# A change to a kernel

A Trainium2 kernel in raw Bass. Each change is traced through the code before it is run; then its result is given, and at the end why.

## The inputs

The reference program's inputs, by name, type and shape:

~~~text
x: float32 [16, 256, 512]
ctx_1024: float32 [16, 256, 512]
L0_attn_norm_w: float32 [512]
L0_attn_Wq: float32 [512, 512]
L0_attn_Wk: float32 [512, 512]
L0_attn_Wv: float32 [512, 512]
L0_attn_Wbeta: float32 [8, 512]
L0_attn_bbeta: float32 [8]
L0_attn_Wig: float32 [8, 512]
L0_attn_big: float32 [8]
L0_attn_Wog: float32 [8, 512]
L0_attn_bog: float32 [8]
L0_attn_Wout: float32 [512, 512]
L0_attn_bout: float32 [512]
L0_ffn_gamma: float32 [512]
L0_ffn_beta: float32 [512]
L0_ffn_gate_w: float32 [8, 512]
L0_ffn_w1: float32 [8, 512, 2048]
L0_ffn_b1: float32 [8, 2048]
L0_ffn_w2: float32 [8, 2048, 512]
L0_ffn_b2: float32 [8, 512]
~~~

## The kernel

This version passes the check below. Parts that the changes do not touch are left out, as marked.

~~~python
import math
from contextlib import ExitStack
import numpy as np
import concourse.bass as bass
from concourse import mybir
F32 = mybir.dt.float32
F32R = mybir.dt.float32r
ALU = mybir.AluOpType
ACT = mybir.ActivationFunctionType
P = 128
B, L, D = 16, 256, 512
NH, DH = 8, 64
HALF = DH // 2
NT = L // P
KC = D // P
WARM_UP = 13
E, F = 8, 2048
NM = 4
# ... lines 19 to 21 left out
SLAB = F // SC
# ... lines 23 to 25 left out
DW = P + L
RMS_EPS, LN_EPS = 1e-6, 1e-5
DECAY, THETA = 0.9, 10000.0
SBUF_FROM = 16512
class Step:
    def __init__(self, n, i=None, stride=1):
        self.n, self.i, self.stride = n, i, stride
    def __add__(self, k):
        return Step(self.n + k, self.i, self.stride)
    def __sub__(self, k):
        return self + (-k)
    def within(self, count):
        return 0 <= self.n < count
    def after(self, per, done=0):
        at = self.n * per + done
        return at if self.i is None else self.i * (self.stride * per) + at
    def pair(self, per, done=0):
        at = self.n // 2 * per + done
        return at if self.i is None else self.i * per + at
    @property
    def index(self):
        return self.after(1)
    @property
    def odd(self):
        return self.n % 2
# ... lines 51 to 59 left out
def layer_program(nc, scope, x, xT, ctx_in, norm_w, wT, wgT, bg, woutT, bout, gamma, beta, w1, b1, w2, b2,
# ... lines 61 to 66 left out
    T = NM * P
    home, top = {}, [SBUF_FROM]
    def sb(name, shape, dt=F32):
        home[name] = top[0]
        top[0] += -(-math.prod(shape[1:]) * 4 // 32) * 32
        return over(name, shape, dt, home[name])
    def over(name, shape, dt, at):
        return nc.alloc_sbuf_tensor_at(name, shape, dt, offset=at)
    def bank(name, cols=512):
# ... lines 76 to 84 left out
    bout_all = sb("bout_all", [P, 1, D])
# ... lines 86 to 95 left out
    xb = [xb_both[:, p * NT:(p + 1) * NT, :] for p in range(2)]
# ... lines 97 to 103 left out
    f_all = sb("f_all", [P, NH, DW])
    decays = sb("decays", [P, NH, DW])
    rot = sb("rot", [P, 2 * NT, 2 * D])
    rot_a, rot_b = [rot[:, j, :] for j in range(NT)], [rot[:, NT + j, :] for j in range(NT)]
    v_sb = [sb(f"v{p}", [P, NT, D]) for p in range(2)]
    qkT = sb("qkT", [P, 2, KC, L])
    qT, kT = qkT[:, 0], qkT[:, 1]
    probs = sb("probs", [P, 4, DW])
    yT_hi = sb("yT_hi", [P, KC, L], F32R)
    yT_lo = sb("yT_lo", [P, KC, L], F32R)
    ctx_parts = sb("ctx_parts", [P, 2 * NT, D], F32R)
    ctx_hi, ctx_lo = ctx_parts[:, 0:NT, :], ctx_parts[:, NT:2 * NT, :]
    res = sb("res", [P, NT, D])
# ... lines 117 to 139 left out
    turn = [bank(f"turn{n}") for n in range(2)]
    qk_ps = bank("qk_ps", 1024)
    v_ps = bank("v_ps")
    s_ps = bank("s_ps")
    y_ps = bank("y_ps")
    gate_ps = bank("gate_ps")
# ... lines 146 to 150 left out
    sumsq_done, rms_pre, rms_done = sem("sumsq_done"), sem("rms_pre"), sem("rms_done")
    rms_stored, rms_in, rope_scaled = sem("rms_stored"), sem("rms_in"), sem("rope_scaled")
    xb_done, xT_in = sem("xb_done"), sem("xT_in")
# ... lines 154 to 156 left out
    gates_turned, gates_tok = sem("gates_turned"), sem("gates_tok")
    f_stored, f_in, f_cleared, decay_done = sem("f_stored"), sem("f_in"), sem("f_cleared"), sem("decay_done")
    v_mm, qk_mm, v_done, rope_done = sem("v_mm"), sem("qk_mm"), sem("v_done"), sem("rope_done")
    rot_done, qo_done = sem("rot_done"), sem("qo_done")
    qk_turned, qkT_done = sem("qk_turned"), sem("qkT_done")
    s_mm, probs_done = sem("s_mm"), sem("probs_done")
    y_mm, y_hi_done, y_lo_done = sem("y_mm"), sem("y_hi_done"), sem("y_lo_done")
    out_mm, res_done, stats_done = sem("out_mm"), sem("res_done"), sem("stats_done")
# ... lines 165 to 168 left out
    ctx_hi_done, ctx_lo_done, mem_grown = sem("ctx_hi_done"), sem("ctx_lo_done"), sem("mem_grown")
    u_done, stats2_done, x2_done, x2_stored = sem("u_done"), sem("stats2_done"), sem("x2_done"), sem("x2_stored")
    CONSTS = 7
    W_GATES = KC
# ... lines 173 to 185 stand in the diff
        with eng.Fori(0, (B - 4) // 2) as i:
            for n in (2, 3):
                body(Step(n, i, 2))
        for n in range(B - 2, B + 2):
            body(Step(n))
# ... lines 191 to 198 left out
    e_minus_half = sb("minus_half_b", [P, NM])
    e_ln_eps = sb("ln_eps_b", [P, NM])
    gamma_sb = sb("gamma_sb", [P, KC])
    beta_sb = sb("beta_sb", [P, KC])
    b1_cols = sb("b1_cols", [P, E * FC])
    def later(name, at, cols=SLAB, k=KC, dt=F32R):
# ... lines 205 to 219 stand in the diff
    w2_hi = [later("w2_hi0", home["wqkv_hi"] + 2 * half), later("w2_hi1", home["wout_hi"])]
    w2_lo = [later("w2_lo0", home["wqkv_lo"] + 2 * half), later("w2_lo1", home["wout_lo"])]
    e_stats = [sb(f"stats_b{n}", [P, NM, 6]) for n in range(2)]
    e_mean_var = [sb(f"mean_var_b{n}", [P, NM, 2]) for n in range(2)]
# ... lines 224 to 230 stand in the diff
    w2_in = [sem(f"w2_in{s}") for s in range(2)]
    w1_hi_done, w1_lo_done = sem("w1_hi_done"), sem("w1_lo_done")
# ... lines 233 to 241 left out
    xnT_hi_done, xnT_lo_done = sem("xnT_hi_done"), sem("xnT_lo_done")
# ... lines 243 to 246 left out
    def late(e, c):
        return e.i is None and e.n == E - 1 and c >= FC - CS
# ... lines 249 to 254 left out
    with nc.Block() as block:
        @block.sync
        def _(sp):
            def load_x(b):
                if b.n >= 2:
                    sp.wait_ge(xb_done, (b - 2).after(1, 1))
                sp.dma_start(x_sb[b.odd][:], x[b.index].rearrange("(j p) d -> p j d", p=P)).then_inc(x_in[b.odd], 16)
# ... lines 262 to 268 left out
            for g in range(3):
                sp.dma_start(wg_raw[:, :, g * NH:(g + 1) * NH], wgT[g].rearrange("(k p) n -> p k n", p=P)).then_inc(const_in, 16)
                sp.dma_start(gate_bias[g * NH:(g + 1) * NH, :], bg[g].rearrange("(n a) -> n a", a=1)).then_inc(const_in, 16)
# ... lines 272 to 298 left out
            def body(b):
                if (b + 1).within(B):
                    spread_rms(b + 1)
                if (b + 2).within(B):
                    load_x(b + 2)
                    load_xT(b + 2)
                if b.within(B):
                    if b.n >= 2:
                        sp.wait_ge(u_done, (b - 2).after(NT, NT))
                    sp.dma_start(c_sb[b.odd][:], ctx_in[b.index].rearrange("(j p) d -> p j d", p=P)).then_inc(ctx_loaded[b.odd], 16)
                if (b - 2).within(B):
                    sp.wait_ge(x2_done, (b - 2).after(NT, NT))
                    two = (b - 2).index * NT
                    sp.dma_start(x2_dram[bass.ds(two, NT)].rearrange("j p d -> p j d"), res[:]).then_inc(x2_stored, 16)
                if (b + 1).within(B):
                    spread_f(b + 1)
# ... lines 315 to 322 left out
            def load_w1(e, s):
                sp.dma_start(w1_raw[s % 2][:], w1[e.index].rearrange("(k p) f -> p k f", p=P)[:, :, s * SLAB:(s + 1) * SLAB])\
                    .then_inc(w1_in[s % 2], 16)
            def load_w2(e, s):
                sp.dma_start(w2_raw[s % 2][:], w2[e.index].rearrange("(s c p) d -> s p c d", p=P, c=CS)[s])\
                    .then_inc(w2_in[s % 2], 16)
            def load_tokens(e):
                sp.dma_start(x2[:], x2_view[e.index]).then_inc(x2_in, 16)
            def load_b2(e):
                sp.dma_start(b2_all[:, 0, :], b2[e.index].partition_broadcast(P)).then_inc(b2_in, 16)
            def store(e):
                sp.wait_ge(out_done, e.after(NM, NM))
# ... lines 335 to 346 left out
            for n in range(0, 2):
                body(Step(n))
            with sp.Fori(0, (B - 4) // 2) as i:
# ... lines 350 to 373 stand in the diff
                expert(Step(0, i), True)
            expert(Step(E - 1), False)
            last = Step(E - 1)
            for m in range(NM):
                sp.wait_ge(out_done, last.after(NM, m + 1))
                sp.dma_start(out_view[last.index, :, m, :], e_res[:, m, :]).then_inc(out_stored, 16)
            sp.wait_ge(out_stored, 16 * (E - 1 + NM))
        @block.scalar
        def _(act):
            def square_x(b):
                act.wait_ge(x_in[b.odd], b.pair(16, 16))
                if b.n >= 1:
                    act.wait_ge(rms_pre, (b - 1).after(1, 1))
                    act.wait_ge(sumsq_done, (b - 1).after(NT, NT))
                for j in range(NT):
                    if j >= 1:
                        act.wait_ge(sumsq_done, b.after(NT, j))
                    act.activation(squares[:], x_sb[b.odd][:, j, :], ACT.Square, scale=float(D) ** -0.5,
                                   accum_out=sumsq[:, j:j + 1]).then_inc(sumsq_done, 1)
            def x_high(b):
                act.wait_ge(xT_in, b.after(16, 16))
                if b.n >= 2:
                    act.wait_ge(qk_mm, (b - 2).after(NT, NT))
                act.activation(xT_hi[b.odd], xT_raw[:], ACT.Copy).then_inc(xT_hi_done, 1)
            def scale_rope(b):
# ... lines 399 to 403 left out
                for j in range(NT):
                    act.activation(rope_x[:, j, :], rope_sb[:, j, :], ACT.Copy,
                                   scale=rms[:, b.odd, j:j + 1]).then_inc(rope_scaled, 1)
# ... lines 407 to 431 left out
            def gate(b):
                act.wait_ge(gates_summed, b.after(1, 1))
                if b.n >= 1:
                    act.wait_ge(f_stored, (b - 1).after(16, 16))
                    act.wait_ge(decay_done, (b - 1).after(NH, NH))
                    act.wait_ge(gates_turned, (b - 1).after(1, 1))
                act.activation(gates[:], gates_sum[:], ACT.Sigmoid, bias=gate_bias[:]).then_inc(gates_done, 1)
            def keep_qkT(b, j):
                if b.n == 0 and j == 0:
                    act.wait_ge(w_lo, W_OUT)
                if b.n >= 1 and j == 0:
                    act.wait_ge(s_mm, (b - 1).after(NH, NH))
                for n, dst in enumerate((qT, kT)):
                    act.wait_ge(qk_turned, b.after(2 * NT, 2 * j + n + 1))
                    act.activation(dst[:, :, j * P:(j + 1) * P], turn[n][:].rearrange("p (k t) -> p k t", k=KC),
                                   ACT.Copy).then_inc(qkT_done, 1)
            def square_ctx(b):
                act.wait_ge(ctx_loaded[b.odd], b.pair(16, 16))
# ... lines 450 to 455 left out
                act.activation(ctx_hi, c_sb[b.odd][:], ACT.Copy).then_inc(ctx_hi_done, 1)
            def grow_memory(b):
                for j in range(NT):
# ... lines 459 to 461 left out
                    act.activation(c_sb[b.odd][:, j, :], memory(b)[j], ACT.Identity, bias=one[:],
                                   scale=grow[:, j:j + 1]).then_inc(mem_grown, 1)
            def scale_x2(b):
                act.wait_ge(shift_done, b.after(1, 1))
                for j in range(NT):
                    act.activation(res[:, j, :], res[:, j, :], ACT.Identity, bias=shift[:, j:j + 1],
                                   scale=rstd[:, j:j + 1]).then_inc(x2_done, 1)
            def body(b):
                if (b - 1).within(B) and b.n <= B - 1:
                    keep_qkT(b - 1, 1)
                if (b + 1).within(B) and b.n >= 0:
                    x_high(b + 1)
# ... lines 474 to 494 stand in the diff
                    keep_qkT(b, 0)
                if (b + 1).within(B):
                    gate_low(b + 1)
                    gate(b + 1)
                if b.n == -1:
                    scale_rope(b + 1)
                    for n in (0, 1):
# ... lines 502 to 511 stand in the diff
                    scale_rope(b + 1)
            def split_w1(e, s):
                e, s = slab(e, s)
                act.wait_ge(w1_in[s % 2], e.after(16 * SC // 2, 16 * (s // 2 + 1)))
                if e.i is None and e.n == 0 and s < 2:
                    act.wait_ge(qk_mm, NT * B)
                else:
                    act.wait_ge(up_mm, e.after(FC, CS * (s - 1)))
                act.activation(w1_hi[s % 2][:], w1_raw[s % 2][:], ACT.Copy).then_inc(w1_hi_done, 1)
            def split_w2(e, s):
                e, s = slab(e, s)
                act.wait_ge(w2_in[s % 2], e.after(16 * SC // 2, 16 * (s // 2 + 1)))
                if e.i is None and e.n == 0 and s < 2:
                    if s == 1:
                        act.wait_ge(out_mm, NT * B)
                else:
                    act.wait_ge(down_mm, e.after(FC, CS * (s - 1)))
                act.activation(w2_hi[s % 2][:], w2_raw[s % 2][:], ACT.Copy).then_inc(w2_hi_done, 1)
            def token_high(e, k):
                act.wait_ge(xn_turned, e.after(KC, k + 1))
                act.activation(turn[k % 2][:], turn[k % 2][:], ACT.Identity, bias=beta_sb[:, k:k + 1],
                               scale=gamma_sb[:, k:k + 1]).then_inc(xnT_done, 1)
                act.wait_ge(xnT_done, e.after(KC, k + 1))
                act.activation(xnT_hi[e.odd][:, k, :], turn[k % 2][:], ACT.Copy).then_inc(xnT_hi_done, 1)
            def expert_normalize(e, n):
                src, dst = ((x2, xn), (e_res, e_res))[n]
                act.wait_ge(e_shift_done[n], e.after(1, 1))
# ... lines 539 to 545 stand in the diff
            def gelu(e, c):
                act.wait_ge(up_mm, e.after(FC, c + 1))
                act.activation(up_ps[c % 2][:], up_ps[c % 2][:], ACT.Gelu,
# ... lines 549 to 556 stand in the diff
                    if c % CS == 1 and (more or c // CS + 1 < SC):
                        split_w2(e, c // CS + 1)
                    if c == 3 and e.n >= 1:
                        expert_normalize(e - 1, 1)
                    if c == 9 and more:
                        expert_normalize(e + 1, 0)
# ... lines 563 to 567 left out
        def _(pool):
# ... lines 569 to 586 left out
            def rms_scale(b):
                pool.wait_ge(sumsq_done, b.after(NT, NT))
                if b.n >= 2:
                    pool.wait_ge(rope_scaled, (b - 2).after(NT, NT))
                    pool.wait_ge(gates_tok, (b - 2).after(NT + 1, NT + 1))
                    pool.wait_ge(rms_stored, (b - 2).after(32, 32))
                scale = rms[:, b.odd, :]
                pool.tensor_tensor(scale, sumsq[:], rms_eps[:], ALU.add).then_inc(rms_pre, 1)
# ... lines 595 to 599 left out
            def norm_scale(b):
# ... lines 601 to 607 left out
                pool.tensor_tensor(rstd[:], mean_var[1][:, :, 1], shift[:], ALU.add).then_inc(var_eps, 1)
# ... lines 609 to 614 left out
            def context_low(b):
# ... lines 616 to 618 left out
                pool.tensor_tensor(ctx_lo, c_sb[b.odd][:], ctx_hi.bitcast(F32), ALU.subtract).then_inc(ctx_lo_done, 1)
            def rotate(b, j):
                pool.wait_ge(rope_done, b.after(NT, j + 1))
                a = rot_a[j]
                pool.tensor_tensor(a, a, rot_b[j], ALU.add).then_inc(rot_done, 1)
# ... lines 624 to 627 left out
            def residual(b):
                pool.wait_ge(x_in[b.odd], b.pair(16, 16))
                if b.n == 0:
                    pool.wait_ge(tables_in, 16 * 3)
                if b.n >= 2:
                    pool.wait_ge(res_done, (b - 2).after(NT, NT))
                pool.tensor_tensor(xb[b.odd][:], x_sb[b.odd][:], bout_all[:].broadcast_to([P, NT, D]), ALU.add).then_inc(xb_done, 1)
            def body(b):
                if (b + 1).within(B):
                    if b.n == -1:
                        x_low(b + 1)
                    rms_scale(b + 1)
                    if b.n >= 0:
                        x_low(b + 1)
                if (b - 2).within(B):
                    norm_scale(b - 2)
                if (b - 1).within(B):
                    context_low(b - 1)
                if b.n == B:
# ... lines 647 to 658 stand in the diff
                pool.tensor_tensor(e_rstd[n][:], e_mean_var[n][:, :, 1], e_ln_eps[:], ALU.add).then_inc(e_var_eps[n], 1)
                pool.tensor_tensor(e_shift[n][:], e_mean_var[n][:, :, 0], minus_one[:], ALU.mult).then_inc(e_minus_mean[n], 1)
                pool.wait_ge(e_var_eps[n], e.after(1, 1))
                pool.tensor_tensor(e_rstd[n][:], e_rstd[n][:], e_minus_half[:], ALU.pow).then_inc(e_rstd_done[n], 1)
                pool.wait_ge(e_minus_mean[n], e.after(1, 1))
                pool.wait_ge(e_rstd_done[n], e.after(1, 1))
                pool.tensor_tensor(e_shift[n][:], e_shift[n][:], e_rstd[n][:], ALU.mult).then_inc(e_shift_done[n], 1)
            def add_b2(e):
                pool.wait_ge(x2_in, e.after(16, 16))
                pool.wait_ge(b2_in, e.after(16, 16))
                pool.wait_ge(xn_done, e.after(NM, NM))
                if e.n >= 1:
                    pool.wait_ge(e_res_done, e.after(NM, 0))
                else:
                    pool.wait_ge(u_done, NT * B)
                pool.tensor_tensor(x2b[:], x2[:], b2_all[:].broadcast_to([P, NM, D]), ALU.add).then_inc(x2b_half, 1)
                pool.wait_ge(x2b_half, e.after(1, 1))
                pool.tensor_tensor(x2b[:], x2b[:], x2[:], ALU.add).then_inc(x2b_done, 1)
            def first_w1_low():
                pool.wait_ge(w1_hi_done, 1)
                pool.tensor_tensor(w1_lo[0], w1_raw[0], w1_hi[0].bitcast(F32), ALU.subtract).then_inc(w1_lo_done, 1)
            def split_w2(e, s):
                e, s = slab(e, s)
                pool.wait_ge(w2_hi_done, e.after(SC, s + 1))
                pool.tensor_tensor(w2_lo[s % 2][:], w2_raw[s % 2][:], w2_hi[s % 2][:].bitcast(F32), ALU.subtract)\
                    .then_inc(w2_lo_done, 1)
# ... lines 685 to 704 left out
            last = Step(E - 1)
# ... lines 706 to 712 left out
        def _(dve):
# ... lines 714 to 735 left out
            def token_gates(b):
# ... lines 737 to 742 left out
                for j in range(NT):
                    dve.tensor_scalar(g_tok[:, j, :], tok[:, j, NH:2 * NH], rms[:, b.odd, j:j + 1], float(DH) ** -0.5,
                                      ALU.mult, ALU.mult).then_inc(gates_tok, 1)
                dve.tensor_copy(o_tok[:, b.odd], tok[:, :, 2 * NH:NG]).then_inc(gates_tok, 1)
            def clear_f(b):
# ... lines 748 to 750 left out
                dve.memset(f_all[:, :, P:P + 1], 0.0).then_inc(f_cleared, 1)
            def scan(b, n):
                dve.wait_ge(f_cleared, b.after(1, 1))
                if b.n >= 1:
                    dve.wait_ge(probs_done, (b - 1).after(NH, n + 1))
                dve.tensor_tensor_scan(decays[:, n, :], f_all[:, n, :], diag[:], 0.0, ALU.mult, ALU.add).then_inc(decay_done, 1)
            def gate_v(b, j):
                dve.wait_ge(v_mm, b.after(NT, j + 1))
                dve.wait_ge(gates_tok, b.after(NT + 1, NT + 1))
                if b.n >= 2 and j == 0:
                    dve.wait_ge(y_mm, (b - 2).after(KC, KC))
                dve.tensor_tensor(v_sb[b.odd][:, j, :].rearrange("p (h d) -> p h d", h=NH),
                                  v_ps[:].rearrange("p (h d) -> p h d", h=NH),
                                  g_tok[:, j, :].unsqueeze(2).broadcast_to([P, NH, DH]), ALU.mult).then_inc(v_done, 1)
            def rope_parts(b, j):
                dve.wait_ge(qk_mm, b.after(NT, j + 1))
                dve.wait_ge(rope_scaled, b.after(NT, j + 1))
                if b.n >= 1:
                    dve.wait_ge(qk_turned, (b - 1).after(2 * NT, 2 * NT))
# ... lines 770 to 777 left out
            def weigh(b, n):
                dve.wait_ge(s_mm, b.after(NH, n + 1))
                dve.wait_ge(decay_done, b.after(NH, n + 1))
                if n >= 4:
                    dve.wait_ge(y_mm, b.after(KC, (n - 4) // 2 + 1))
                elif b.n >= 1:
                    dve.wait_ge(y_mm, (b - 1).after(KC, (n + 4) // 2 + 1))
                dve.tensor_tensor(probs[:, n % 4, :], score_banks(b)[n % 2][:, 0:DW], decays[:, n, :], ALU.mult).then_inc(probs_done, 1)
            def y_low(b, c):
# ... lines 787 to 799 stand in the diff
                    dve.wait_ge(eps_scaled, (b - 1).after(2, 1))
                elif n == 1 and b.n >= 1:
                    dve.wait_ge(minus_mean, (b - 1).after(1, 1))
                    dve.wait_ge(var_eps, (b - 1).after(1, 1))
                for j in range(NT):
                    dve.wait_ge(made, b.after(NT, j + 1))
                    dve.bn_stats(stats[:, j, :], res[:, j, :]).then_inc(seen, 1)
                dve.wait_ge(seen, b.after(NT, NT))
                dve.memset(moment[:], 0.0)
                for j in range(NT):
                    dve.bn_aggr(mean_var[n][:, j, :], stats[:, j, :]).then_inc(mean_done[n], 1)
            def add_memory(b):
                dve.wait_ge(mean_done[0], b.after(NT, NT))
                for j in range(NT):
                    dve.wait_ge(mem_grown, b.after(NT, j + 1))
                    dve.scalar_tensor_tensor(out=res[:, j, :], in0=res[:, j, :], scalar=mean_var[0][:, j, 0:1],
                                             in1=c_sb[b.odd][:, j, :], op0=ALU.subtract, op1=ALU.mult).then_inc(u_done, 1)
            def body(b):
                if b.n == B + 1:
# ... lines 819 to 826 stand in the diff
                    if (b - 1).within(B) and n % 2 == 0:
                        weigh(b - 1, n)
                        weigh(b - 1, n + 1)
                    if b.within(B) and n == 2:
                        token_gates(b)
# ... lines 832 to 839 stand in the diff
                    if b.within(B) and n == 3:
                        rope_parts(b, 0)
# ... lines 842 to 847 left out
                    if b.n == 0 and n >= NH - KC:
                        weights_low(3, [n - (NH - KC)])
                if (b - 1).within(B):
                    y_low(b - 1, KC - 1)
                if b.within(B):
# ... lines 853 to 869 stand in the diff
                    dve.tensor_copy(sums[:].rearrange("p a t -> p (a t)"), memory_raw[:, 0:2 * P]).then_inc(sums_made, 1)
            def expert_stats(e, n):
                src = (x2, e_res)[n]
                if n == 0:
                    dve.wait_ge(x2_in, e.after(16, 16))
                for m in range(NM):
                    if n == 1:
                        dve.wait_ge(e_res_done, e.after(NM, m + 1))
                    dve.bn_stats(e_stats[n][:, m, :], src[:, m, :]).then_inc(e_stats_done[n], 1)
                dve.wait_ge(e_stats_done[n], e.after(NM, NM))
                dve.memset(moment[:], 0.0)
                for m in range(NM):
                    dve.bn_aggr(e_mean_var[n][:, m, :], e_stats[n][:, m, :]).then_inc(e_mean_done[n], 1)
            def token_low(e, k):
                dve.wait_ge(xnT_hi_done, e.after(KC, k + 1))
                dve.tensor_tensor(xnT_lo[e.odd][:, k, :], turn[k % 2][:], xnT_hi[e.odd][:, k, :].bitcast(F32), ALU.subtract)\
                    .then_inc(xnT_lo_done, 1)
            def split_hidden(e, c):
# ... lines 888 to 893 stand in the diff
                dve.tensor_tensor(low, up_ps[c % 2][:], high.bitcast(F32), ALU.subtract).then_inc(hid_lo_done, 1)
            def finish(e):
                dve.wait_ge(out_stored, e.after(16, 0))
                for m in range(NM):
                    dve.wait_ge(tile_mm, m + 1)
                    dve.tensor_tensor(e_res[:, m, :], acc[m][:], x2b[:, m, :], ALU.add).then_inc(e_res_done, 1)
                    dve.wait_ge(e_res_done, e.after(NM, m + 1))
                    dve.bn_stats(e_stats[1][:, m, :], e_res[:, m, :]).then_inc(e_stats_done[1], 1)
                    dve.wait_ge(e_stats_done[1], e.after(NM, m + 1))
# ... lines 903 to 910 left out
            def expert_residual(e):
                dve.wait_ge(down_mm, e.after(FC, FC))
                dve.wait_ge(x2b_done, e.after(1, 1))
                if e.n >= 1:
# ... lines 915 to 924 stand in the diff
                        split_hidden(e, c)
                    if e.n >= 1:
                        if c == 0:
                            expert_residual(e - 1)
                        if c == 1:
                            expert_stats(e - 1, 1)
# ... lines 931 to 939 left out
        def _(pe):
# ... lines 941 to 943 left out
            def gate_products(b):
# ... lines 945 to 947 left out
                else:
                    pe.wait_ge(gates_tok, (b - 1).after(NT + 1, NT + 1))
# ... lines 950 to 963 left out
            def project_share(b, g):
# ... lines 965 to 971 left out
                elif k == 0 and n == 0 and j == 0 and b.n >= 2:
                    pe.wait_ge(mem_grown, (b - 2).after(NT, NT))
# ... lines 974 to 978 left out
                mm = exact_product(pe, dst, xT_hi[b.odd][:, k, tok], xT_lo[b.odd][:, k, tok],
                                   wqkv_hi[:, k, n * D:(n + 1) * D], wqkv_lo[:, k, n * D:(n + 1) * D],
                                   k == 0, k == KC - 1)
                if k == KC - 1 and n == 2:
                    mm.then_inc(v_mm, 1)
                if k == KC - 1 and n == 1:
                    mm.then_inc(qk_mm, 1)
# ... lines 986 to 992 stand in the diff
                        else:
                            pe.wait_ge(ident_made, 3)
                        for k in range(KC):
                            mm = pe.transpose(turn[n][:, k * P:(k + 1) * P],
                                              rot_a[j][:, n * D + k * P:n * D + (k + 1) * P], ident[:])
                        mm.then_inc(qk_turned, 1)
            def scores(b, c):
                if c == 0:
# ... lines 1001 to 1019 stand in the diff
                y = value_bank(b, c)
                v = v_sb[b.odd]
                pe.wait_ge(probs_done, b.after(NH, 2 * c + 2))
                for n in (2 * c, 2 * c + 1):
                    rows = slice(n % 2 * DH, (n % 2 + 1) * DH)
                    pe.matmul(y[rows, 0:L], v[:, 0, n * DH:(n + 1) * DH], probs[:, n % 4, P:DW],
                              start=True, stop=False)
                for n in (2 * c, 2 * c + 1):
                    rows = slice(n % 2 * DH, (n % 2 + 1) * DH)
                    mm = pe.matmul(y[rows, P:L], v[:, 1, n * DH:(n + 1) * DH], probs[:, n % 4, 0:P],
                                   start=False, stop=True)
                mm.then_inc(y_mm, 1)
            def slot(b, n):
                if b.within(B):
                    project_share(b, 3 * n)
                    project_share(b, 3 * n + 1)
# ... lines 1036 to 1046 stand in the diff
                    if n == 2:
# ... lines 1048 to 1062 stand in the diff
                            pe.wait_ge(y_lo_done, b.after(KC, k + 1))
                        tok = slice(j * P, (j + 1) * P)
                        mm = exact_product(pe, out_banks(b)[j][:], yT_hi[:, k, tok], yT_lo[:, k, tok],
                                           wout_hi[:, k, :], wout_lo[:, k, :], k == 0, k == KC - 1)
                    mm.then_inc(out_mm, 1)
            def cross_memory(b):
                if b.n == 0:
                    pe.wait_ge(sums_made, 1)
# ... lines 1071 to 1076 stand in the diff
                pe.matmul(later, sums[:, 0, :], ctx_hi[:, 1, :], start=True, stop=False)
                pe.matmul(later, sums[:, 0, :], ctx_lo[:, 1, :], start=False, stop=False)
                pe.matmul(later, sums[:, 1, :], ctx_hi[:, 0, :], start=False, stop=False)
                pe.matmul(later, sums[:, 1, :], ctx_lo[:, 0, :], start=False, stop=True).then_inc(mem_mm, 1)
            def body(b):
                for n in range(NH):
                    slot(b, n)
                if b.n == B:
                    cross_memory(b - 1)
                if b.within(B):
                    turn_qk(b, 0)
                if (b + 1).within(B):
# ... lines 1089 to 1094 stand in the diff
                    turn_qk(b, 1)
            def turn_tokens(e, k):
                if k == 0:
# ... lines 1098 to 1103 stand in the diff
            def up(e, c, k):
                s = c // CS
                if k == 0:
                    if c % CS == 0:
                        pe.wait_ge(w1_lo_done, e.after(SC, s + 1))
                    if c >= 2 or e.n >= 1:
                        pe.wait_ge(hid_lo_done, e.after(FC, c - 1))
# ... lines 1111 to 1117 stand in the diff
                mm = exact_product(pe, up_ps[c % 2][:], w1_hi[s % 2][:, k, cols], w1_lo[s % 2][:, k, cols],
                                   xnT_hi[e.odd][:, k, :], xnT_lo[e.odd][:, k, :], k == 0, k == KC - 1)
                if k == KC - 1:
                    mm.then_inc(up_mm, 1)
# ... lines 1122 to 1126 left out
            def down(e, c):
# ... lines 1128 to 1130 left out
                for m in range(NM):
                    if c == 0 and e.n >= 1:
                        pe.wait_ge(e_res_done, e.after(NM, m + 1 - NM))
# ... lines 1134 to 1140 stand in the diff
                pe.wait_ge(w2_lo_done, e.after(SC, SC))
                for m in range(NM):
# ... lines 1143 to 1145 left out
                        mm = down_share(e, c, m)
                    mm.then_inc(tile_mm, 1)
# ... lines 1148 to 1154 stand in the diff
                        turn_tokens(e + 1, c - 11)
                if more:
                    for k in range(KC):
                        up(e + 1, 0, k)
# ... lines 1159 to 1201 left out
~~~

## The check

Each version is built for the chip and then run in the instruction-level simulator with its race detector on. The run must end, and the outputs must be finite and agree with the reference within bounds. A version can fail by a data race, a semaphore race, a deadlock, NaN or inf, wrong values, a read of memory that it has not written, or a refusal by the build. The simulator fills memory that was never written with NaN and refuses most reads of bytes that still belong to an earlier tile.

## Change 1, to the kernel above

~~~diff
--- before.py
+++ after.py
@@ -173,13 +173,13 @@
     W_OF = {2: W_GATES + KC, 0: W_GATES + 2 * KC, 1: W_GATES + 3 * KC}
     W_OUT = W_GATES + 4 * KC
     def score_banks(b):
-        return (s_ps, gate_ps) if b.n == B - 1 and b.i is None else turn
+        return turn
     def value_bank(b, c):
-        return y_ps if c % 2 == 0 or b.n == B - 1 and b.i is None else s_ps
+        return (y_ps, s_ps)[c % 2]
     def out_banks(b):
-        return (s_ps, y_ps) if b.n == B - 1 and b.i is None else (y_ps, s_ps)
+        return y_ps, s_ps
     def memory(b):
-        return (turn[0][:], turn[1][:]) if b.n == B - 1 and b.i is None else (qk_ps[:, 0:D], qk_ps[:, D:2 * D])
+        return qk_ps[:, 0:D], qk_ps[:, D:2 * D]
     def steps(eng, body):
         for n in range(-1, 2):
             body(Step(n))
@@ -205,15 +205,15 @@
         return over(name, [P, k, cols], dt, at)[:]
     half = KC * T * 4
     x2 = x_both[:]
-    xn = later("xn", home["rot"], D, NM, F32)
+    xn = later("xn", home["xT_parts0"], D, NM, F32)
     xnT_hi = [later("xnT_hi0", home["wqkv_hi"]), later("xnT_hi1", home["decays"])]
     xnT_lo = [later("xnT_lo0", home["wqkv_lo"]), later("xnT_lo1", home["qkT"])]
     x2b = c_both[:]
     e_res = xb_both[:]
-    b2_all = v_sb[0][:, 0:1, :]
-    hid_hi, hid_lo = [[on_y.rearrange("p k t -> p (k t)")[:, n * T:(n + 1) * T] for n in range(2)]
-                      for on_y in (yT_hi[:], yT_lo[:])]
-    w1_raw = [later("w1_raw0", home["xT_parts0"], dt=F32), later("w1_raw1", home["f_all"], dt=F32)]
+    b2_all = probs[:, 0:2, :].rearrange("p n c -> p (n c)")[:, 0:D].unsqueeze(1)
+    hid_hi, hid_lo = [[over(f"hid_{part}{n}", [P, T], F32R, home[at] + n * T * 4)[:] for n in range(2)]
+                      for part, at in (("hi", "bout_all"), ("lo", "v0"))]
+    w1_raw = [later("w1_raw0", home["f_all"], dt=F32), later("w1_raw1", home["rot"], dt=F32)]
     w2_raw = [later("w2_raw0", home["xT_raw"], dt=F32), later("w2_raw1", home["rot"] + half, dt=F32)]
     w1_hi = [later("w1_hi0", home["wqkv_hi"] + half), later("w1_hi1", home["xT_parts1"])]
     w1_lo = [later("w1_lo0", home["wqkv_lo"] + half), later("w1_lo1", home["ctx_parts"])]
@@ -224,7 +224,7 @@
     e_rstd = [sb(f"rstd_b{n}", [P, NM]) for n in range(2)]
     e_shift = [sb(f"shift_b{n}", [P, NM]) for n in range(2)]
     minus_one = sb("minus_one", [P, NM])
-    acc = [s_ps, y_ps, qk_ps[:, 0:D], qk_ps[:, D:2 * D]]
+    acc = [y_ps, s_ps, qk_ps[:, 0:D], qk_ps[:, D:2 * D]]
     up_ps = [v_ps, gate_ps]
     e_const_in = sem("const_in_b")
     w1_in = [sem(f"w1_in{s}") for s in range(2)]
@@ -350,24 +350,22 @@
                 for n in (2, 3):
                     body(Step(n, i, 2))
             body(Step(B - 2))
+            sp.wait_ge(xb_done, B)
+            sp.wait_ge(x2_stored, 16 * (B - 3))
+            load_tokens(Step(0))
             body(Step(B - 1))
             ahead, last = Step(0), Step(B - 1)
-            sp.wait_ge(sumsq_done, last.after(NT, NT))
-            sp.wait_ge(xb_done, last.after(1, 1))
-            sp.wait_ge(x2_stored, 16 * (B - 3))
-            load_tokens(ahead)
-            sp.wait_ge(qk_mm, (last - 1).after(NT, NT))
-            load_w1(ahead, 0)
             sp.wait_ge(gates_turned, last.after(1, 1))
             sp.wait_ge(f_stored, last.after(16, 16))
             load_w2(ahead, 0)
-            sp.wait_ge(y_mm, (last - 1).after(KC, KC))
+            sp.wait_ge(decay_done, last.after(NH, NH))
+            load_w1(ahead, 0)
+            sp.wait_ge(qk_turned, last.after(2 * NT, 2 * NT))
+            load_w1(ahead, 1)
+            load_w2(ahead, 1)
+            body(Step(B))
+            sp.wait_ge(y_mm, last.after(KC, KC))
             load_b2(ahead)
-            body(Step(B))
-            sp.wait_ge(decay_done, last.after(NH, NH))
-            load_w1(ahead, 1)
-            sp.wait_ge(qk_turned, last.after(2 * NT, 2 * NT))
-            load_w2(ahead, 1)
             body(Step(B + 1))
             sp.wait_ge(x2_stored, 16 * B)
             with sp.Fori(0, E - 1) as i:
@@ -474,21 +472,17 @@
                     square_x(b + 1)
                 if b.n == 0:
                     weights_high(3)
-                if b.n == B:
-                    expert_normalize(Step(0), 0)
-                    act.wait_ge(e_const_in, 16 * 3)
-                    token_high(Step(0), 0)
-                    token_high(Step(0), 1)
                 for c in range(KC):
                     if (b - 1).within(B):
                         y_high(b - 1, c)
-                    if b.n == B and c == 0:
-                        token_high(Step(0), 2)
-                        token_high(Step(0), 3)
-                    if b.n == B and c == 2:
-                        split_w2(Step(0), 0)
                     if (b - 2).within(B) and b.n <= B and c == 0:
                         scale_x2(b - 2)
+                    if b.n == B - 1 and c == 2:
+                        expert_normalize(Step(0), 0)
+                    if b.n == B and c in (1, 3):
+                        gelu(Step(0), c // 2)
+                    if b.n == B and c == 0:
+                        split_w2(Step(0), 0)
                 if b.n == -1:
                     weights_high(2)
                 if b.within(B):
@@ -502,10 +496,12 @@
                         weights_high(n)
                 if b.n == B - 1:
                     split_w1(Step(0), 0)
+                    act.wait_ge(e_const_in, 16 * 3)
+                    for k in range(KC):
+                        token_high(Step(0), k)
+                    keep_qkT(b, 1)
                 if (b - 1).within(B):
                     grow_memory(b - 1)
-                if b.n == B - 1:
-                    keep_qkT(b, 1)
                 if b.within(B):
                     square_ctx(b)
                 if b.n >= 0 and (b + 1).within(B):
@@ -539,7 +535,7 @@
                 if n == 0 and e.n >= 1:
                     act.wait_ge(xn_turned, e.after(KC, 0))
                 elif n == 0:
-                    act.wait_ge(qk_turned, 2 * NT * B)
+                    act.wait_ge(qk_mm, NT * (B - 1))
                 for m in range(NM):
                     act.activation(dst[:, m, :], src[:, m, :], ACT.Identity, bias=e_shift[n][:, m:m + 1],
                                    scale=e_rstd[n][:, m:m + 1]).then_inc((xn_done, out_done)[n], 1)
@@ -549,8 +545,9 @@
                                bias=b1_cols[:, bass.ds(e.after(FC, c), 1)]).then_inc(gelu_done, 1)
             def expert(e, more):
                 for c in range(FC):
-                    gelu(e, c)
-                    if e.i is None and e.n == 0 and c == 1:
+                    if c >= 2 or e.i is not None or e.n != 0:
+                        gelu(e, c)
+                    if e.i is None and e.n == 0 and c == 3:
                         scale_x2(Step(B - 1))
                     if c % CS == 0 and (more or c // CS + 1 < SC):
                         split_w1(e, c // CS + 1)
@@ -647,12 +644,13 @@
                     split_w2(Step(0), 0)
                 if b.within(B):
                     rotate(b, 0)
+                if b.n == B - 1:
+                    expert_scale(Step(0), 0)
                 if b.within(B):
                     rotate(b, 1)
                 if (b + 1).within(B):
                     residual(b + 1)
                 if b.n == B - 1:
-                    expert_scale(Step(0), 0)
                     first_w1_low()
             def expert_scale(e, n):
                 pool.wait_ge(e_mean_done[n], e.after(NM, NM))
@@ -787,13 +785,12 @@
                 dve.wait_ge(y_hi_done, b.after(KC, c + 1))
                 dve.tensor_tensor(yT_lo[:, c, :], value_bank(b, c)[:, 0:L], yT_hi[:, c, :].bitcast(F32),
                                   ALU.subtract).then_inc(y_lo_done, 1)
-            def add_residual(b):
-                if b.n >= 1:
+            def add_residual(b, j):
+                if b.n >= 1 and j == 0:
                     dve.wait_ge(x2_stored, (b - 1).after(16, 16))
                 dve.wait_ge(xb_done, b.after(1, 1))
-                for j in range(NT):
-                    dve.wait_ge(out_mm, b.after(NT, j + 1))
-                    dve.tensor_tensor(res[:, j, :], out_banks(b)[j][:], xb[b.odd][:, j, :], ALU.add).then_inc(res_done, 1)
+                dve.wait_ge(out_mm, b.after(NT, j + 1))
+                dve.tensor_tensor(res[:, j, :], out_banks(b)[j][:], xb[b.odd][:, j, :], ALU.add).then_inc(res_done, 1)
             def norm_stats(b, n):
                 made, seen = ((res_done, stats_done), (u_done, stats2_done))[n]
                 if n == 0 and b.n >= 1:
@@ -819,8 +816,6 @@
                     add_memory(b - 2)
                     norm_stats(b - 2, 1)
                 for n in range(NH):
-                    if b.n == B and n in (2, 4, 6):
-                        y_low(b - 1, n // 2 - 1)
                     if (b - 2).within(B) and b.n <= B and n == 0:
                         add_memory(b - 2)
                         norm_stats(b - 2, 1)
@@ -832,8 +827,12 @@
                         gate_v(b, 0)
                     if (b - 1).within(B) and b.n != B and n in (3, 5, 7):
                         y_low(b - 1, (n - 3) // 2)
-                    if b.n == B:
-                        first_tokens(n)
+                    if b.n == B and n in (3, 5, 7):
+                        y_low(b - 1, (n - 3) // 2)
+                    if b.n == B and n == 4:
+                        split_hidden(Step(0), 0)
+                    if b.n == B - 1 and n == 4:
+                        expert_stats(Step(0), 0)
                     if b.n == 0 and n == 0:
                         weights_low(1)
                         dve.wait_ge(w_lo, W_OF[1])
@@ -853,17 +852,17 @@
                     rope_parts(b, 1)
                 if b.n == -1:
                     weights_low(2)
-                if b.n == B - 1:
-                    expert_stats(Step(0), 0)
                 if (b + 1).within(B):
                     sum_gates(b + 1)
-                if (b - 1).within(B):
-                    add_residual(b - 1)
-                    if b.n == B:
-                        split_hidden(Step(0), 0)
-                    norm_stats(b - 1, 0)
                 if b.n == B:
                     split_hidden(Step(0), 1)
+                if (b - 1).within(B):
+                    for j in range(NT):
+                        add_residual(b - 1, j)
+                        if b.n == B - 1:
+                            token_low(Step(0), 2 * j)
+                            token_low(Step(0), 2 * j + 1)
+                    norm_stats(b - 1, 0)
                 if b.n == -1:
                     weights_low(0)
                     dve.wait_ge(tables_in, 16 * 3)
@@ -888,6 +887,9 @@
                 dve.wait_ge(gelu_done, e.after(FC, c + 1))
                 if (c >= 2 or e.n >= 1) and not late(e, c):
                     dve.wait_ge(down_mm, e.after(FC, c - 1))
+                elif not late(e, c):
+                    dve.wait_ge(xb_done, B)
+                    dve.wait_ge(y_mm, KC * (B - 1))
                 high, low = hidden_parts(e, c)
                 dve.tensor_copy(high, up_ps[c % 2][:]).then_inc(hid_hi_done, 1)
                 dve.wait_ge(hid_hi_done, e.after(FC, c + 1))
@@ -915,10 +917,6 @@
                     dve.wait_ge(out_stored, e.after(16, 0))
                 for m in range(NM):
                     dve.tensor_tensor(e_res[:, m, :], acc[m][:], x2b[:, m, :], ALU.add).then_inc(e_res_done, 1)
-            def first_tokens(n):
-                if n in (1, 3):
-                    token_low(Step(0), n - 1)
-                    token_low(Step(0), n)
             def expert(e, more):
                 for c in range(FC):
                     if c >= 2 or e.n >= 1:
@@ -986,7 +984,9 @@
             def turn_qk(b, j):
                     pe.wait_ge(qo_done, b.after(NT, j + 1))
                     for n in range(2):
-                        if j == 1:
+                        if j == 1 and b.n == B - 1 and b.i is None:
+                            pe.wait_ge(xnT_lo_done, KC - 1 + n)
+                        elif j == 1:
                             pe.wait_ge(qkT_done, b.after(2 * NT, n + 1))
                         elif b.n >= 1:
                             pe.wait_ge(probs_done, (b - 1).after(NH, NH))
@@ -1001,19 +1001,13 @@
                     pe.wait_ge(qkT_done, b.after(2 * NT, 2 * NT))
                 if c >= 1:
                     pe.wait_ge(probs_done, b.after(NH, 2 * c))
-                elif b.n == B - 1 and b.i is None:
-                    pe.wait_ge(res_done, (b - 1).after(NT, NT))
-                    pe.wait_ge(gates_tok, b.after(NT + 1, NT + 1))
                 halves = (slice(0, DH), slice(DH, 2 * DH))
                 for rows, bank in zip(halves, score_banks(b)):
                     pe.matmul(bank[:, 0:P], kT[rows, c, P:L], qT[rows, c, P:L], start=True, stop=True)
                 for rows, bank in zip(halves, score_banks(b)):
                     pe.matmul(bank[:, P:DW], kT[rows, c, 0:P], qT[rows, c, 0:L], start=True, stop=True).then_inc(s_mm, 1)
             def weighted_values(b, c):
-                single = b.n == B - 1 and b.i is None
-                if c >= 1 and single:
-                    pe.wait_ge(y_lo_done, b.after(KC, c))
-                elif c >= 2:
+                if c >= 2:
                     pe.wait_ge(y_lo_done, b.after(KC, c - 1))
                 elif c == 0 and b.n >= 1:
                     pe.wait_ge(res_done, (b - 1).after(NT, NT))
@@ -1036,11 +1030,10 @@
                 late_turn = b.n <= B - 1
                 if (b - 1).within(B) and (n % 2 == 0 and not (late_turn and n == 0) or late_turn and n == 1):
                     scores(b - 1, n // 2)
-                if b.n == B and n < KC:
-                    turn_tokens(Step(0), n)
-                elif b.n == B:
-                    up(Step(0), 0, n - KC)
-                if (b - 1).within(B) and b.n != B and n in (2, 4, 6):
+                if b.n == B and n % 2 == 1:
+                    for k in (n // 2 * 2, n // 2 * 2 + 1):
+                        up(Step(0), k // KC, k % KC)
+                if (b - 1).within(B) and n in (2, 4, 6):
                     weighted_values(b - 1, n // 2 - 1)
                 if b.within(B):
                     project_share(b, 3 * n + 2)
@@ -1048,15 +1041,16 @@
                         turn_gates(b)
                 if (b - 1).within(B) and late_turn and n == 0:
                     turn_qk(b - 1, 1)
-                if (b - 1).within(B) and (n == NH - 1 or b.n == B and n % 2 == 1):
+                if (b - 1).within(B) and n == NH - 1:
                     weighted_values(b - 1, n // 2)
             def project_out(b):
                 if b.n == 0:
                     pe.wait_ge(w_lo, W_OUT)
                 for j in range(NT):
-                    if j == 0 and b.n == B - 1 and b.i is None:
-                        pe.wait_ge(probs_done, b.after(NH, NH))
-                    elif j == 0:
+                    if b.n == B - 2 and b.i is None and j == 1:
+                        turn_tokens(Step(0), 0)
+                        turn_tokens(Step(0), 1)
+                    if j == 0:
                         pe.wait_ge(y_lo_done, b.after(KC, KC - 1))
                     for k in range(KC):
                         if j == 0:
@@ -1071,6 +1065,8 @@
                 pe.wait_ge(ctx_lo_done, b.after(1, 1))
                 if (b + 1).within(B):
                     pe.wait_ge(rope_done, (b + 1).after(NT, NT))
+                else:
+                    pe.wait_ge(mem_grown, NT * (B - 1))
                 now, later = memory(b)
                 pe.matmul(now, sums[:, 0, :], ctx_hi[:, 0, :], start=True, stop=False)
                 pe.matmul(now, sums[:, 0, :], ctx_lo[:, 0, :], start=False, stop=True).then_inc(mem_mm, 1)
@@ -1089,6 +1085,9 @@
                     gate_products(b + 1)
                 if (b - 1).within(B):
                     project_out(b - 1)
+                if b.n == B - 1:
+                    turn_tokens(Step(0), 2)
+                    turn_tokens(Step(0), 3)
                 if (b - 1).within(B) and b.n != B:
                     cross_memory(b - 1)
                 if b.n == B - 1:
@@ -1098,6 +1097,8 @@
                     pe.wait_ge(xn_done, e.after(NM, NM))
                 if k >= 2 or e.n >= 1:
                     pe.wait_ge(xnT_lo_done, e.after(KC, k - 1))
+                else:
+                    pe.wait_ge(qkT_done, 2 * NT * (B - 1) + k + 1)
                 for m in range(NM):
                     mm = pe.transpose(turn[k % 2][:, m * P:(m + 1) * P], xn[:, m, k * P:(k + 1) * P], ident[:])
                 mm.then_inc(xn_turned, 1)
@@ -1111,7 +1112,7 @@
                     elif c == 0:
                         pe.wait_ge(v_done, NT * B)
                     else:
-                        pe.wait_ge(probs_done, NH * B)
+                        pe.wait_ge(gates_tok, (NT + 1) * B)
                 if c == 0:
                     pe.wait_ge(xnT_lo_done, e.after(KC, k + 1))
                 cols = slice(c % CS * P, (c % CS + 1) * P)
@@ -1134,7 +1135,7 @@
                     elif c == 0 and m < NT:
                         pe.wait_ge(res_done, NT * (B - 1) + m + 1)
                     elif c == 0:
-                        pe.wait_ge(mem_grown, NT * (B - 1))
+                        pe.wait_ge(mem_grown, NT * (B - 1) + m - NT + 1)
                     mm = down_share(e, c, m)
                 mm.then_inc(down_mm, 1)
             def down_tiles(e):
@@ -1148,7 +1149,8 @@
             def expert(e, more):
                 for c in range(1, FC):
                     for k in range(KC):
-                        up(e, c, k)
+                        if c >= 2 or e.i is not None or e.n != 0:
+                            up(e, c, k)
                     if not late(e, c - 1):
                         down(e, c - 1)
                     if more and 11 <= c < 11 + KC:
~~~

### Trace

1. The diff, hunk by hunk.
- Bank helpers: batch 15 now uses `turn` for scores, `y_ps`/`s_ps` for values and output, `qk_ps` for memory.
- Aliases: `xn` to `xT_parts0`, `b2_all` to `probs`, `hid_hi` to `bout_all`, `hid_lo` to `v0`, `w1_raw` to `f_all` and `rot`. `acc` swaps `s_ps` and `y_ps`.
- SP: tokens load before `body(Step(B - 1))`; weight loads are reordered; b2 follows `y_mm` of batch 15.
- ACT: normalize and `token_high` move into body 15; two GELUs move into body 16; `scale_x2(Step(B - 1))` goes to c=3.
- Pool: `expert_scale` moves between the two rotates.
- DVE: stats, `token_low` and `split_hidden` move; `add_residual` takes j.
- PE: `turn_tokens` moves around `project_out(14)`; `up` moves to odd slots of body 16; several waits change.

2. Token load. The wait `sumsq_done` is removed. Does xb_done 16 cover the Square reads of `x_sb[1]`? Pool body 14 runs `rms_scale(15)`, with `pool.wait_ge(sumsq_done, b.after(NT, NT))` (32), before `residual(15)`, which increments xb_done to 16. So the squares are covered. x2_stored 16*13=208 is reached by the stores of batches 0..12, all issued by SP body 14; no fourteenth store is in flight yet, so that count is exact.

3. Can SP stall body 15 for ever? `residual(15)` needs rope of 14 and `res_done` of 13, both produced in bodies numbered 14. `add_residual(13)` needs the store of 12, already issued. Nothing there needs SP body 15.

4. `xn` on `xT_parts0`, 4*512*4=8192 bytes. Even batches use it, batch 14 last. `act.wait_ge(qk_mm, NT * (B - 1))` is 30, the last projection of batch 14. Batch 15 uses parts 1.

5. Normalize placement. ACT waits for `e_shift_done` after `y_high(14,2)`. Pool supplies it after `rotate(15,0)`, which needs `rope_parts(15,0)` at DVE n=3 and `expert_stats` at n=4. Those need y_high of 14 only for c=0 (y_low at n=3). PE slots 6 and 7 need y_low 0 and 1, whose y_high came earlier. No cycle.

6. Body 15 chain. PE `turn_qk(15,0)` fills both turn banks; ACT `keep_qkT(15,0)` takes qkT_done to 61 and 62. `turn_tokens(0,k)` waits `2 * NT * (B - 1) + k + 1` = 61, 62, so neither bank is overwritten early. It sits after out_mm for j=0, so DVE `add_residual(14,0)` can pass to `token_low` 0 and 1. Tokens 2 and 3 wait xnT_lo_done 1 and 2. `turn_qk(15,1)` waits 3 and 4, the last readers of turn[0] and turn[1].

7. `split_w1(0,0)` precedes `token_high` on ACT and needs w1 slab 0, which SP loads after decay_done of 15. If the scans ran in body 16, this would be a cycle. The scan call is left out; f of 15 is spread by SP in body 14, and the scan waits on `probs_done` of 14, completed by DVE n=6 of body 15, so a call in body 15 is possible. SP body 15 needs only u_done 13 and x2_done 13, both produced early. `add_residual(14,0)` also needs x2_stored of 13, issued in SP body 15.

8. Later in ACT body 15, `keep_qkT(15,1)` comes before `grow_memory(14)`. PE's `cross_memory(14)` comes before `turn_qk(15,1)` and waits on ctx_lo_done and rope_done, not on that growth. No cycle.

9. Body 16. PE: scores at even slots, `up` k pairs at slots 1, 3, 5, 7, giving c=0 then c=1 with k 0..3. v_ps is free by v_done 32, gate_ps by gates_tok 48. DVE n=4 weighs 4 and 5, then `split_hidden(0,0)` waits gelu 1. ACT reaches that after y_high(15,1), which needs PE slot 4, which needs probs 4 from DVE n=2. Slot 6 needs probs 6, incremented before the split, and y_low 0. It closes.

10. `gelu(0,1)` follows y_high(15,3), and `split_hidden(0,1)` follows y_low(15,3). Slot 7 needs y_low(15,1) at DVE n=5. No wait points backwards.

11. Could `scale_x2(Step(B - 1))` at c=3 block SP? SP body 17 waits for it before loading w1 slab 2. xnT has SLAB columns and feeds T=512, so SLAB=512 and CS=4; slab 2 is split at c=4, after c=3. GELU 2 and 3 use slab 0. `down(0,0)` waits res_done and mem_grown 31/32, from body 16. No cycle.

12. PSUM for `acc`: y_ps and s_ps are gated by res_done 31 and 32, qk_ps halves by mem_grown 31 and 32. `cross_memory(15)` gains `pool`-independent `pe.wait_ge(mem_grown, NT * (B - 1))`, which protects qk_ps from the reads of growth 14. The Trainium skill's PSUM page says two engines in one bank and quadrant at once collide; these waits separate them. Project_out(15) writes y_ps after y_low 2 and s_ps after y_low 3.

13. Aliases. Aliases. `b2_all` takes 512 of the 768 columns of `probs[:, 0:2, :]` after y_mm 64. w1_raw0 (8192) fits f_all (12288) after decay_done; w1_raw1 and w2_raw1 split rot's 16384 after qk_turned. hid_lo's 4096 bytes equal v0, last read by y_mm 60, which is waited on. hid_hi needs 4096 bytes at `bout_all`, which holds 2048; what follows is left out. The bout read is closed by xb_done 16; the second half cannot be settled.

14. Operands: `hid_*` stay F32R, as `exact_product` and bitcast expect, and the b2 view remains [P,1,D]. `w1_lo1` on ctx_parts is still behind `grow_memory(15)` on ACT's queue, which precedes `split_w1(0,1)`.

15. No printed line gives a cycle or an unordered access. The riskiest new access is the interleaved use of `turn` by tokens and by q/k, closed by `pe.wait_ge(xnT_lo_done, KC - 1 + n)`. The open doubts are the neighbour of bout_all and the place of the scans. The forecast is a pass.

Verdict before the run: it passes the check (chance of passing: 71 in 100).

### Result

The version passed the check.

## Why change 1 passed

A near version failed with a data race:

~~~text
PsumBankConflict: PSUM bank conflict (core 0): PE WRITE(qk_ps) and the earlier Activation READ(qk_ps) both use PSUM bank 2, partitions 0-31, and nothing orders them: the earlier instruction is Activation instruction #386 and engine PE is only synchronized with Activation instructions through #385.
Prior Instruction I-884 : ACT Activation wait:S[ctx_lo_done]>=16 out=[dt.float32@c_both_61_set+1024:[[2048, 128], [1, 512]]] in=[dt.float32@qk_ps_set:[[1024, 128], [1, 512]], dt.float32@one_88_set:[[1, 128], [1, 1]], dt.float32@memory_raw_84_set+258:[[260, 128], [1, 1]], 0] func=ActivationFunctionType.Identity  update:S[mem_grown]++1
[cut]
~~~

From that version to this one:

~~~diff
--- before.py
+++ after.py
@@ -1066,4 +1066,6 @@
                 if (b + 1).within(B):
                     pe.wait_ge(rope_done, (b + 1).after(NT, NT))
+                else:
+                    pe.wait_ge(mem_grown, NT * (B - 1))
                 now, later = memory(b)
                 pe.matmul(now, sums[:, 0, :], ctx_hi[:, 0, :], start=True, stop=False)
@@ -1134,5 +1136,5 @@
                         pe.wait_ge(res_done, NT * (B - 1) + m + 1)
                     elif c == 0:
-                        pe.wait_ge(mem_grown, NT * (B - 1))
+                        pe.wait_ge(mem_grown, NT * (B - 1) + m - NT + 1)
                     mm = down_share(e, c, m)
                 mm.then_inc(down_mm, 1)
~~~

The place most likely to break is `qk_ps` when the first expert takes it over. `memory(b)` now returns `qk_ps[:, 0:D], qk_ps[:, D:2 * D]` for batch 15 too, so `grow_memory(15)` reads these banks late, and `acc[2]` and `acc[3]` are the same halves. The line that keeps it right is `pe.wait_ge(mem_grown, NT * (B - 1) + m - NT + 1)` in `down`: 31 for m=2 and 32 for m=3, one count per batch-15 read.

In the near version that line waited for `NT * (B - 1)` = 30, which covers batches 0 to 14 only. Its message names the read I-884, Activation #386: `ctx_lo_done` >= 16, first half of `qk_ps`, output in the second half of `c_both`. That is `grow_memory(15)` for j=0, whose increment is the 31st. PE was synchronized only through #385. The PE instruction is cut; it is likely the m=2 share of `down(Step(0), 0)`.

The kernel before the change kept the wait at 30 safely because batch 15's memory lay in the `turn` banks. The rule is in the message and in the Trainium skill's PSUM page: TensorE writing and ScalarE reading one bank and quadrant must be ordered. The near version on a chip was not run.

The trace in hindsight. The forecast was right. Step 12 decided it: "qk_ps halves by mem_grown 31 and 32" is the exact wait that the near version lacked. Step 15 gave the riskiest place to `turn`, whereas the run of the near version points to `qk_ps`. Step 7 rested on the left-out place of the scan calls and step 13 on the left-out allocation after `bout_all`; the pass settles both as far as the check goes. Step 14's ctx_parts argument leans on waits in `grow_memory` that are left out.

To carry over. When a batch's data moves into PSUM banks that a later stage reuses, recount the semaphore thresholds with which that later stage takes over those banks, so that each includes the new last reader of its bank.
